# A change to a kernel

A Trainium2 kernel in raw Bass. Each change is traced through the code before it is run; then its result is given, and at the end why.

## The inputs

From the reference program:

~~~python
kernel_name = 'mk_recurrent_d1_jaxref_r4_1ce301'
~~~

The reference program's inputs, by name, type and shape:

~~~text
L0_attn_x: float32 [2, 2048, 256]
L0_attn_W_qkv: float32 [768, 256]
L0_attn_W_proj: float32 [256, 256]
L0_attn_b_proj: float32 [256]
L0_attn_ln_gamma: float32 [256]
L0_attn_ln_beta: float32 [256]
L0_attn_spatial_centers: float32 [256, 2]
L0_ffn_wqkv: float32 [2, 256, 1536]
L0_ffn_q_scale: float32 [2, 64]
L0_ffn_k_scale: float32 [2, 64]
L0_ffn_wo: float32 [2, 512, 256]
L0_ffn_ln_g: float32 [2, 256]
L0_ffn_ln_b: float32 [2, 256]
L0_ffn_w1: float32 [2, 256, 1364]
L0_ffn_b1: float32 [2, 1364]
L0_ffn_w2: float32 [2, 682, 256]
L0_ffn_b2: float32 [2, 256]
~~~

## The kernel

This version passes the check below. Parts that the changes do not touch are left out, as marked.

~~~python
from contextlib import ExitStack
import numpy as np
import concourse.bass as bass
from concourse import mybir
P = 128
F32 = mybir.dt.float32
BF16 = mybir.dt.bfloat16
ALU = mybir.AluOpType
ACT = mybir.ActivationFunctionType
AX = mybir.AxisListType
RMAX = bass.bass_isa.ReduceOp.max
BANK = 512
B, N, D = 2, 2048, 256
T = B * N
HEADS, HD = 16, 16
SCALE = float(HD) ** -0.5
PTS = 256
LN_EPS = 1e-5
CHUNK = 512
NCHUNK = T // CHUNK
JT = CHUNK // P
NMB = 2 * D // P
QC = N // CHUNK
KB = N // P
STEPS = B * QC * KB
GROUPS = B * QC
PARTS = 3
TERM_ROWS = 6 * HD
SHIFT_ROWS = 2
CT = 32
AUG = TERM_ROWS + SHIFT_ROWS
LEAD = KB + 10
MSTEP = 13
PRING = 16
SRING = 3
ST_USES = STEPS + GROUPS
PAIRS = STEPS // 2
PV_USES = KB // 4 * 2
PVH = GROUPS * PV_USES
VW = 32
LAYERS = 2
WINDOW = 128
NWIN = N // WINDOW
LH, LD = 8, 64
COLS = 64
INNER = LH * LD
PAIR = P // LD
NPAIR = LH // PAIR
HID = int(D * 4 * 2 / 3)
HB = 6
FULL = HID // P
REST = HID - FULL * P
SHARED = 2 * FULL
SHARED_ROWS = 64 + REST
PLAIN_SPOT = ((2, 0), (2, 1), (3, 0), (3, 1), (3, 2))
U_WAITS = {0: 2, 2: 3, 3: 4, 4: 6}
HIDDEN_COLS = SHARED * P + SHARED_ROWS
QK_SCALE = 8.0
NORM_MIN = 1e-12
MASKED = 1e25
ITEMS = LAYERS * B
DIST_MIN = 1e-6
BIAS_STRENGTH = 0.1
PV_PLAN = {10: (0, 0, 0), 12: (0, 0, 1), 14: (0, 4, 0), 0: (-1, 4, 1),
           2: (-1, 8, 0), 4: (-1, 8, 1), 6: (-1, 12, 0), 7: (-1, 12, 1)}
HALF = CHUNK // 2
SUMS_STEP = 7
FIRST_STEP = 9
def build(nc, x, wqkT, wvT, wpT, b_proj, gamma, beta, centers, centersT, wqkv, qk_gain, qk_gain_swapped, rotary,
          wo, ln_gain, ln_bias, w1, b1, w2, b2, out):
    xT_dram = nc.dram_tensor("xT_scratch", (2, P, T), F32, kind="Internal").ap()
    q_dram = nc.dram_tensor("q_parts", (HEADS, HD, PARTS, T), BF16, kind="Internal").ap()
    k_dram = nc.dram_tensor("k_parts", (HEADS, HD, PARTS, T), BF16, kind="Internal").ap()
    res_dram = nc.dram_tensor("res_scratch", (T, D), F32, kind="Internal").ap()
    acc_dram = nc.dram_tensor("acc_scratch", (B, HEADS, P, N), F32, kind="Internal").ap()
    with ExitStack() as top:
        def sem(name):
            return top.enter_context(nc.semaphore(name))
        banks = top.enter_context(nc.psum_tensor("banks", [P, 8, BANK], F32))
        def keep(name, shape, dt):
            return top.enter_context(nc.sbuf_tensor(name, shape, dt))
        ident = keep("ident", [P, P], F32)
        identb = keep("identb", [P, P], BF16)
        wqkv_sb = keep("wqkv_sb", [P, LAYERS, 2, 3 * INNER], F32)
        w1_sb = keep("w1_sb", [P, LAYERS, 2, HIDDEN_COLS], F32)
        w2_sb = keep("w2_sb", [P, LAYERS, HB, D], F32)
        wp_sb = keep("wp_sb", [P, 2, D], F32)
        b1_sb = keep("b1_sb", [P, LAYERS, SHARED + 1], F32)
        b2_sb = keep("b2_sb", [P, LAYERS, 2], F32)
        lng_sb = keep("lng_sb", [P, LAYERS, 2], F32)
        lnb_sb = keep("lnb_sb", [P, LAYERS, 2], F32)
        gains = keep("gains", [P, LAYERS, 4, LD], F32)
        early = ExitStack()
        def sb(name, shape, dt):
            return early.enter_context(nc.sbuf_tensor(name, shape, dt))
        wqk_sb = sb("wqk_sb", [P, 2, 2 * D], F32)
        wv_sb = sb("wv_sb", [P, 2, D], F32)
        gamma_sb = sb("gamma_sb", [P, D], F32)
        beta_sb = sb("beta_sb", [P, D], F32)
        bproj_sb = sb("bproj_sb", [P, D], F32)
        crow = sb("crow", [P, 2, PTS], F32)
        ccol = sb("ccol", [P, 3, 2], F32)
        dist = sb("dist", [P, 3, PTS], F32)
        dtmp = sb("dtmp", [P, 3, PTS], F32)
        bias_exp = sb("bias_exp", [P, 3, PTS], F32)
        dmax = sb("dmax", [P, 8], F32)
        v_all = sb("v_all", [P, T // P, D], F32)
        q_aug = sb("q_aug", [P, B, N], BF16)
        k_aug = sb("k_aug", [P, B, N], BF16)
        v_cur = sb("v_cur", [P, B, KB, VW], F32)
        pair_max = sb("pair_max", [P, 2, QC, 2], F32)
        row_max = sb("row_max", [P, QC], F32)
        shift = sb("shift", [P, QC, SHIFT_ROWS], BF16)
        phase1 = ExitStack()
        def pb(name, shape, dt):
            return phase1.enter_context(nc.sbuf_tensor(name, shape, dt))
        x_in = pb("x_in", [P, 2, JT, D], F32)
        xn = pb("xn", [P, 2, JT, D], F32)
        xn2 = pb("xn2", [P, JT, D], F32)
        xnT = pb("xnT", [P, 2, 2, CHUNK], F32)
        stats = pb("stats", [P, JT, 6], F32)
        total = pb("total", [P, JT, 2], F32)
        between = pb("between", [P, JT], F32)
        mean = pb("mean", [P, 2, JT], F32)
        variances = pb("variances", [P, 2, 2, JT], F32)
        roots = pb("roots", [P, 2, 2, JT], F32)
        rstd = pb("rstd", [P, 2, 2, JT], F32)
        ratio = pb("ratio", [P, 2, JT], F32)
        rest = pb("rest", [P, NMB, CHUNK], F32)
        parts = pb("parts", [P, NMB, PARTS, CHUNK], BF16)
        phase1.close()
        probs = sb("probs", [P, PRING, CHUNK], F32)
# ... lines 133 to 135 left out
        def fb(name, shape, dt=F32):
            return late.enter_context(nc.sbuf_tensor(name, shape, dt))
# ... lines 138 to 141 left out
        one = fb("one", [P, 1])
# ... lines 143 to 173 left out
        wo_sb = fb("wo_sb", [P, LAYERS, NPAIR, D])
        late.close()
        consts_in = sem("consts_in")
        dist_in = sem("dist_in")
        pool_const = sem("pool_const")
        minus_set = sem("minus_set")
        identb_set = sem("identb_set")
        dist_step = sem("dist_step")
        dist_sqrt = sem("dist_sqrt")
        dist_red = sem("dist_red")
        dist_scale = sem("dist_scale")
        dist_exp = sem("dist_exp")
        bias_ready = sem("bias_ready")
# ... lines 187 to 203 left out
        v_saved = sem("v_saved")
# ... lines 205 to 209 left out
        aug_loaded = [sem(f"aug_loaded{b}") for b in range(B)]
        v_copied = sem("v_copied")
        st_ready = sem("st_ready")
        smax_ready = sem("smax_ready")
        smax_read = sem("smax_read")
        max_step = sem("max_step")
        shift_ready = sem("shift_ready")
        shift_saved = sem("shift_saved")
        prob_ready = sem("prob_ready")
        bias_done = sem("bias_done")
        pv_done = sem("pv_done")
        acc_saved = sem("acc_saved")
        acc_stored = sem("acc_stored")
        phase1_end = sem("phase1_end")
# ... lines 224 to 291 left out
        def at(i, k, n=1, per=1):
            return i * (ITEMS * per) + (k * per + n)
        def parts_of(k):
            return (k // B) % LAYERS, k % B
        def lanes(b):
            return 4 * b
        def place(hh):
            return hh // 4 * 4 + hh % 2 * 2 + hh // 2 % 2
        def head_at(p):
            return p // 4 * 4 + p % 2 * 2 + p // 2 % 2
        def places(n):
            first = 0 if n == 0 else LH // 2
            return range(first, first + LH // 2)
        def is_final(k):
            return k % ITEMS >= ITEMS - B
        def final_of(i, k):
            return i * B + k % B
        def written_out():
            yield 0, 0, True
# ... lines 311 to 315 left out
        def chunks(engine):
            with engine.Fori(0, NCHUNK // 2 - 1) as it:
                for u in range(2):
                    yield it * 2 + u, it, u, True, True
            for u in range(2):
                yield NCHUNK - 2 + u, NCHUNK // 2 - 1, u, u == 0, False
        def ring(h, use):
            return (h * ST_USES + use) % SRING
        def use_of(step):
            return step + (step + KB - MSTEP - 1) // KB
        def turns():
            yield 0, range(FIRST_STEP), False
            for h in range(HEADS - 1):
                yield h, range(FIRST_STEP, FIRST_STEP + STEPS), False
            yield HEADS - 1, range(FIRST_STEP, STEPS + SUMS_STEP + 1), True
        block = top.enter_context(nc.Block())
        NCONST = 4
        AUG_LOADS = 16 * 12
        LN_STEPS = 6
        FF_WEIGHTS = 16 * 12
        @block.sync
        def _(sp):
            xv = x.rearrange("b (c j p) d -> (b c) p j d", p=P, j=JT)
            def load(c, half):
                sp.dma_start(x_in[:, half], xv[c]).then_inc(x_loaded[half], 16)
# ... lines 341 to 360 left out
            def load_aug(h, b):
                for dram, aug, first, single in ((q_dram, q_aug, 0, 0), (k_dram, k_aug, 1, 2)):
                    src = dram[bass.ds(h, 1), :, :, b * N:(b + 1) * N][0].rearrange("d s t -> s d t")
                    for row, part, n in ((0, first, 2), (2, single, 1), (3, 0, 3)):
                        for s_ in range(n):
                            sp.dma_start(aug[(row + s_) * HD:(row + s_ + 1) * HD, b, :], src[part + s_]
                                         ).then_inc(aug_loaded[b], 16)
# ... lines 368 to 405 left out
            def load_weights(group):
                if group == 0:
                    sp.dma_start(wqkv_sb[:], wqkv.rearrange("l (k p) e -> p l k e", p=P)).then_inc(ff_weights, 16)
                elif group == 2:
                    sp.dma_start(w1_sb[:], w1.rearrange("l (k p) e -> p l k e", p=P)).then_inc(ff_weights, 16)
                elif group == 4:
                    sp.dma_start(w2_sb[:], w2.rearrange("l (j p) e -> p l j e", p=P)).then_inc(ff_weights, 16)
                    sp.dma_start(wp_sb[:], wpT.rearrange("(k p) e -> p k e", p=P)).then_inc(ff_weights, 16)
                elif group == 5:
                    sp.dma_start(b1_sb[:], b1).then_inc(ff_weights, 16)
                    sp.dma_start(b2_sb[:], b2).then_inc(ff_weights, 16)
                    sp.dma_start(lng_sb[:], ln_gain).then_inc(ff_weights, 16)
                    sp.dma_start(lnb_sb[:], ln_bias).then_inc(ff_weights, 16)
                elif group == 6:
                    for k, src in ((0, qk_gain), (1, qk_gain_swapped)):
                        for l in range(LAYERS):
                            sp.dma_start(gains[:, l, k::2, :], src[l].partition_broadcast(P)
                                         ).then_inc(ff_weights, 16)
            def store_sums(h, group):
                b, qc = group // QC, group % QC
                sp.wait_ge(acc_saved, h * GROUPS + (group + 2))
                sp.dma_start(acc_dram[b, bass.ds(h, 1), :, qc * CHUNK:(qc + 1) * CHUNK][0], acc_sb[:]
                             ).then_inc(acc_stored, 16)
            def load_window(w, b):
                sp.dma_start(xT[:, 0, b, :, 1:], xT_dram[:, :, bass.ds(w * WINDOW + b * N, WINDOW)]
                             .rearrange("k p t -> p k t")).then_inc(x_window[b], 16)
            def heads():
                yield 0, 1
                with nc.sync.Fori(1, HEADS - 1) as h:
                    yield h, nc.sync.snap(h + 1)
            for h, next_head in heads():
                for group in range(GROUPS):
                    if isinstance(h, int):
                        load_weights(group)
                    if group == QC - 1:
                        sp.wait_ge(st_ready, h * ST_USES + (STEPS // 2 + GROUPS // 2 + 1))
                        load_aug(next_head, 0)
                    if group == GROUPS - 1:
                        sp.wait_ge(st_ready, h * ST_USES + (ST_USES + 1))
                        load_aug(next_head, 1)
                    store_sums(h, group)
            for group in range(GROUPS):
                store_sums(HEADS - 1, group)
                if group == QC - 1:
                    for b in range(B):
                        load_window(0, b)
                    sp.dma_start(tables[:], rotary[0]).then_inc(tables_in, 16)
            for b in range(B):
                sp.wait_ge(aug_loaded[b], AUG_LOADS * HEADS)
            sp.wait_ge(acc_stored, 16 * HEADS * GROUPS + 16)
            sp.wait_ge(phase2_end, 4)
            sp.dma_start(wo_sb[:], wo.rearrange("l (k p) e -> p l k e", p=P)).then_inc(wo_in, 16)
# ... lines 458 to 466 left out
            def load_finals(i):
                for b in range(B):
                    sp.wait_ge(result_stored[b], i * 16 + 16)
                    sp.dma_start(x_win[:, b], x[b, bass.ds(i * WINDOW, WINDOW), :]).then_inc(final_in[b], 16)
                    sp.dma_start(res_win[:, b], res_dram[bass.ds(i * WINDOW + b * N, WINDOW), :]).then_inc(final_in[b], 16)
            def store(i, b):
                sp.wait_ge(result_ready, i * B + (b + 1))
                sp.dma_start(out[b, bass.ds(i * WINDOW, WINDOW), :], s_win[:, b]).then_inc(result_stored[b], 16)
# ... lines 475 to 502 left out
        def _(pool):
            nc.gpsimd.memset(ident[:], 0.0).then_inc(pool_const, 1)
            pool.wait_ge(pool_const, 1)
            nc.gpsimd.affine_select(out=ident[:], in_=ident[:], compare_op=ALU.not_equal, fill=1.0, base=0,
                                    pattern=[[-1, P]], channel_multiplier=1).then_inc(pool_const, 1)
            nc.gpsimd.memset(v_cur[:], 0.0).then_inc(v_copied, 1)
            pool.wait_ge(v_copied, 1)
            nc.gpsimd.memset(v_cur[:, :, :, HD:VW], 1.0).then_inc(v_copied, 1)
            pool.wait_ge(v_copied, 2)
            nc.gpsimd.memset(k_aug[TERM_ROWS:AUG], -1.0).then_inc(minus_set, 1)
            pool.wait_ge(minus_set, 1)
            pool.wait_ge(consts_in, 16 * NCONST)
            nc.gpsimd.tensor_tensor(beta_sb[:], beta_sb[:], bproj_sb[:], ALU.add).then_inc(res_step, 1)
            for c, it, u, ahead, ahead2 in chunks(nc.gpsimd):
                for mb in range(NMB):
                    if mb == 1:
                        pool.wait_ge(res_step, 1)
                        pool.wait_ge(xn2_ready, c + 1)
                        nc.gpsimd.tensor_tensor(xn2[:], xn2[:], beta_sb[:].unsqueeze(1).to_broadcast([P, JT, D]),
                                                ALU.add).then_inc(res_ready, 1)
                    pool.wait_ge(part2, c * NMB + (mb + 1))
                    nc.gpsimd.tensor_tensor(parts[:, mb, 2 if mb < 2 else 0], rest[:, mb], parts[:, mb, 1],
                                            ALU.subtract).then_inc(part3, 1)
                if not ahead2 and not ahead:
                    pool.wait_ge(dist_red, 1)
                    nc.gpsimd.partition_all_reduce(dmax[:, 1:2], dmax[:, 0:1], P, RMAX).then_inc(dist_red, 1)
            pool.wait_ge(v_copied, 2)
            pool.wait_ge(v_saved, NCHUNK + 1)
            def copy_values(h, b):
                nc.gpsimd.tensor_copy(v_cur[:, b, :, 0:HD],
                                      v_all[:, b * KB:(b + 1) * KB, bass.ds(h * HD, HD)]).then_inc(v_copied, 1)
            def apply_bias(h, b):
                for kb in range(3):
                    step = b * QC * KB + kb
                    pool.wait_ge(prob_ready, h * STEPS + (step + 2))
                    rows = P if kb < 2 else 1
                    tile = probs[0:rows, step % PRING, 1:PTS + 1]
                    nc.gpsimd.tensor_tensor(tile, tile, bias_exp[0:rows, kb, :], ALU.mult).then_inc(bias_done, 1)
            def split_max(h, group):
                pool.wait_ge(smax_read, h * PAIRS + ((group + 1) * (PAIRS // GROUPS) + 2))
                pool.wait_ge(shift_saved, h * GROUPS + group)
                for q in range(QC):
                    last = nc.gpsimd.tensor_scalar(row_max[:, q:q + 1], pair_max[:, group % 2, q, 0:1],
                                                   pair_max[:, group % 2, q, 1:2], None, ALU.max)
                last.then_inc(max_step, 1)
                pool.wait_ge(max_step, h * (2 * GROUPS) + (2 * group + 1))
                nc.gpsimd.tensor_copy(shift[:, :, 0], row_max[:]).then_inc(max_step, 1)
                pool.wait_ge(max_step, h * (2 * GROUPS) + (2 * group + 2))
                nc.gpsimd.tensor_tensor(shift[:, :, 1], row_max[:], shift[:, :, 0], ALU.subtract).then_inc(shift_ready, 1)
            def serve_head(h, next_head):
                apply_bias(h, 0)
                split_max(h, 1)
                pool.wait_ge(pv_done, h * PVH + 1)
                copy_values(h, 1)
                for group in range(2, QC + 1):
                    split_max(h, group)
                apply_bias(h, 1)
                if next_head is not None:
                    pool.wait_ge(pv_done, h * PVH + (PVH // 2 + 1))
                    copy_values(next_head, 0)
                for group in range(QC + 1, GROUPS + (next_head is not None)):
                    split_max(h, group)
            copy_values(0, 0)
            pool.wait_ge(bias_ready, 1)
            for h in range(HEADS):
                serve_head(h, h + 1 if h + 1 < HEADS else None)
            pool.wait_ge(bias_done, HEADS * 6)
            nc.gpsimd.memset(xT[:, 1], 0.0).then_inc(ff_const, 1)
            nc.gpsimd.memset(xT[:, 0, :, :, 0:1], 0.0).then_inc(ff_const, 1)
            nc.gpsimd.memset(x1T[:], 0.0).then_inc(ff_const, 1)
            nc.gpsimd.memset(half_power[:], -0.5).then_inc(ff_const, 1)
            nc.gpsimd.memset(one[:], 1.0).then_inc(ff_const, 1)
            nc.gpsimd.memset(mask_prev[:], 0.0).then_inc(ff_const, 1)
            nc.gpsimd.memset(mask[:, 0:WINDOW], MASKED).then_inc(ff_const, 1)
# ... lines 577 to 583 left out
            def rotary_table(l):
                nc.gpsimd.tensor_tensor(tab[:, l], tables[:], gains[:, l], ALU.mult).then_inc(tab_ready, 1)
# ... lines 586 to 596 left out
            def move(dst, src):
                shape = src.shape
                ones = one[:]
                while len(ones.shape) < len(shape):
                    ones = ones.unsqueeze(1)
                return nc.gpsimd.tensor_tensor(dst, src, ones.to_broadcast(shape), ALU.mult)
            def invert_norms(i, k, sums, first, last):
                b = k % B
                norm = norms[:, b, first:last]
                pool.wait_ge(norm_sums, at(i, k, sums, 4))
                nc.gpsimd.tensor_tensor(norm, norm, half_power[:, 0:last - first], ALU.pow).then_inc(inv_norms, 1)
            def invert_k(i, k):
                invert_norms(i, k, 2, LH, 2 * LH)
            def invert_q(i, k, n):
                invert_norms(i, k, 4, n * (LH // 2), (n + 1) * (LH // 2))
# ... lines 612 to 618 left out
            def carry_keys(i, k):
                l, b = parts_of(k)
                pool.wait_ge(scores_done, at(i, k, 2, 2))
                move(kT[:, l, b, :, 0:WINDOW], kT[:, l, b, :, WINDOW:]).then_inc(k_carried, 1)
            def widen_sums(i, k):
                b = k % B
                pool.wait_ge(inv_rows, at(i, k))
                nc.gpsimd.tensor_tensor(oT[:, b].rearrange("p j (r d) -> p (j r) d", d=LD),
                                        row_sums[:, b].unsqueeze(2).to_broadcast([P, LH, LD]),
                                        one[:].unsqueeze(1).to_broadcast([P, LH, LD]), ALU.mult).then_inc(widened, 1)
            def invert_deviation(i, k):
                b = k % B
                pool.wait_ge(var_done, at(i, k))
                nc.gpsimd.tensor_tensor(fmv[:, b, 1:2], fmv[:, b, 1:2], half_power[:, 0:1],
                                        ALU.pow).then_inc(rstd_done, 1)
            def carry_inputs(i, k):
                l, b = parts_of(k)
                pool.wait_ge(x1_ready, at(i, k))
                move(xT[:, l, b, :, 0:1], xT[:, l, b, :, WINDOW:]).then_inc(x_carried, 1)
            def carry_values(i, k):
                l, b = parts_of(k)
                pool.wait_ge(o_done, at(i, k))
                move(vw[:, l, b, 0], vw[:, l, b, 1]).then_inc(v_carried, 1)
            def carry_hidden(i, k):
                l, b = parts_of(k)
                pool.wait_ge(h_done, at(i, k))
                move(x1T[:, l, b, :, 0:1], x1T[:, l, b, :, WINDOW:]).then_inc(x1_carried, 1)
            def next_table(i, k):
                pool.wait_ge(q_crossed, at(i, k + 1))
                pool.wait_ge(tables_in, i * 16 + (16 * (k // ITEMS) + 32))
                rotary_table(k // B % LAYERS)
# ... lines 650 to 702 left out
        def _(act):
            nc.scalar.sem_inc(v_saved, 1)
            def root(c, u):
                act.wait_ge(ln_var, c + 1)
                nc.scalar.activation(roots[:, u], variances[:, u], ACT.Sqrt).then_inc(ln_sqrt, 1)
            def keep_xT(c, u):
                act.wait_ge(xT_done, c + 1)
                nc.scalar.copy(xnT[:, u], banks[:, 0:2, :]).then_inc(xnT_ready, 1)
            def first_part(c, mb):
                act.wait_ge(parts_stored[mb], c * 16 + 16)
                act.wait_ge(qk_done, c * NMB + (mb + 1))
                nc.scalar.copy(parts[:, mb, 0 if mb < 2 else 2], banks[:, 2 + mb, :]).then_inc(part1, 1)
            def second_part(c, mb):
                act.wait_ge(rest_ready, (c + 1) * NMB + (mb + 1))
                nc.scalar.copy(parts[:, mb, 1], rest[:, mb]).then_inc(part2, 1)
            root(0, 0)
            keep_xT(0, 0)
            root(1, 1)
            for c, it, u, ahead, ahead2 in chunks(nc.scalar):
# ... lines 722 to 736 left out
                    root(c + 2, u)
                second_part(c, 3)
                act.wait_ge(v_done, c + 2)
                nc.scalar.copy(v_all[:, bass.ds(c * JT, JT), :],
                               banks[:, 6:8, :].rearrange("p a (j d) -> p (a j) d", d=D)).then_inc(v_saved, 1)
            act.wait_ge(phase1_end, 1)
            def save_shift(group, bank):
                b, qc = (group // QC) % B, group % QC
                nc.scalar.copy(q_aug[TERM_ROWS:AUG, b, qc * CHUNK:(qc + 1) * CHUNK],
                               banks[TERM_ROWS:AUG, bank, 0:CHUNK // 2].bitcast(BF16)).then_inc(shift_saved, 1)
            def save_sums(h, group):
                act.wait_ge(pv_done, h * PVH + ((group + 1) * PV_USES + 1))
                act.wait_ge(acc_stored, (h * GROUPS + group) * 16 + 16)
                nc.scalar.copy(acc_sb[:], banks[:, 3, :]).then_inc(acc_saved, 1)
            nc.scalar.sem_inc(prob_ready, 1)
            nc.scalar.sem_inc(acc_saved, 1)
            act.wait_ge(st_ready, 1)
            save_shift(0, 0)
            act.wait_ge(dist_scale, 1)
            nc.scalar.activation(bias_exp[:], dist[:], ACT.Exp, scale=dmax[:, 4:5]).then_inc(dist_exp, 1)
            for h, steps, ends in turns():
                for step in steps:
                    group, kb, use = step // KB, step % KB, use_of(step)
                    if ends and step >= STEPS:
                        if step == STEPS + SUMS_STEP:
                            save_sums(h, group - 1)
                        continue
                    act.wait_ge(st_ready, h * ST_USES + (use + 2 - (ends and step > STEPS - KB + MSTEP)))
                    act.wait_ge(pv_done, h * PVH + (1 if step < PRING else (step - PRING) // 4 * 2 + 3))
                    nc.scalar.activation(probs[:, step % PRING, :], banks[:, ring(h, use), :], ACT.Exp,
                                         scale=SCALE).then_inc(prob_ready, 1)
                    if kb == MSTEP and not (ends and group + 1 == GROUPS):
                        act.wait_ge(st_ready, h * ST_USES + (use + 3))
                        save_shift(group + 1, ring(h, use + 1))
                    if kb == SUMS_STEP and group > 0:
                        save_sums(h, group - 1)
            act.wait_ge(acc_saved, HEADS * GROUPS + 1)
            act.wait_ge(prob_ready, HEADS * STEPS + 1)
            act.wait_ge(shift_saved, HEADS * GROUPS)
            nc.scalar.sem_inc(phase2_end, 1)
            act.wait_ge(phase2_end, 4)
            act.wait_ge(ff_const, 10)
            act.wait_ge(ff_weights, FF_WEIGHTS)
            nc.scalar.sem_inc(y_kept, B)
            def square(i, k, n):
                b = k % B
                act.wait_ge(qk_ready, at(i, k, 2 - n, 2))
                if n == 0:
                    act.wait_ge(q_crossed, at(i, k))
                nc.scalar.activation(squares[:, b, n], banks[:, lanes(b) + n, :], ACT.Square).then_inc(squares_done, 1)
            def keep_v(i, k):
                l, b = parts_of(k)
                act.wait_ge(v_ready, at(i, k))
                act.wait_ge(v_carried, at(i, k))
                nc.scalar.copy(vw[:, l, b, 1], banks[:, lanes(b) + 3, :]).then_inc(v_kept, 1)
            def keep_q(i, k):
                b = k % B
                act.wait_ge(qkT_done, at(i, k))
                nc.scalar.copy(qT[:, b].rearrange("p j (r t) -> p r j t", r=2),
                               banks[:, lanes(b) + 1:lanes(b) + 3, D:2 * D]
                               .rearrange("p r (j t) -> p r j t", t=LD)).then_inc(qT_kept, 1)
# ... lines 798 to 823 left out
            def keep_spread(i, k):
                b = k % B
                act.wait_ge(spread_done, at(i, k))
                nc.scalar.copy(oT[:, b], banks[:, lanes(b) + 2, :]).then_inc(spread_kept, 1)
            def keep_normed(i, k):
                l, b = parts_of(k)
# ... lines 830 to 847 left out
            def keep_branch(i, k):
                b = k % B
                act.wait_ge(y_done, final_of(i, k) + 1)
                nc.scalar.activation(silu[:, b], banks[:, lanes(b) + 2, 0:D], ACT.Tanh, scale=0.5).then_inc(tanh_done, 1)
                nc.scalar.mul(y_tok[:, b], banks[:, lanes(b) + 2, 0:D], 0.5).then_inc(y_kept, 1)
# ... lines 853 to 878 left out
        def _(dve):
            def norm_stats(c, u):
                for j in range(JT):
                    last = nc.vector.bn_stats(stats[:, j, :], x_in[:, u, j, :])
                last.then_inc(ln_step, 1)
# ... lines 884 to 907 left out
            def residual(c, u):
                dve.wait_ge(res_stored, c * 16 + 16)
                dve.wait_ge(ln_step, c * LN_STEPS + 6)
                dve.wait_ge(xn_ready, c + 1)
                for j in range(JT):
                    last = nc.vector.scalar_tensor_tensor(xn2[:, j, :], xn[:, u, j, :], ratio[:, u, j:j + 1],
                                                          gamma_sb[:], ALU.mult, ALU.mult)
                last.then_inc(xn2_ready, 1)
            def split_rest(c, mb):
                dve.wait_ge(part1, c * NMB + (mb + 1))
                nc.vector.tensor_tensor(rest[:, mb], banks[:, 2 + mb, :], parts[:, mb, 0 if mb < 2 else 2],
                                        ALU.subtract).then_inc(rest_ready, 1)
            nc.vector.sem_inc(rest_ready, NMB)
            dve.wait_ge(pool_const, 2)
            nc.vector.tensor_copy(identb[:], ident[:]).then_inc(identb_set, 1)
            for u in range(2):
                dve.wait_ge(x_loaded[u], 16)
                norm_stats(u, u)
                norm_variance(u, u)
                norm_apply(u, u)
            dve.wait_ge(consts_in, 16 * NCONST)
            for c, it, u, ahead, ahead2 in chunks(nc.vector):
                split_rest(c, 0)
                residual(c, u)
                if not ahead:
                    dve.wait_ge(dist_step, 3)
                    nc.vector.tensor_tensor(dist[:], dist[:], dtmp[:], ALU.add).then_inc(dist_step, 2)
# ... lines 935 to 958 left out
            def max_pair(h, t):
                group, q, half = t // (PAIRS // GROUPS), (t // 2) % QC, t % 2
                if t % (PAIRS // GROUPS) == 0 and h * GROUPS + group >= 2:
                    dve.wait_ge(max_step, 2 * (h * GROUPS + group - 2) + 1)
                dve.wait_ge(smax_ready, h * PAIRS + (t + 1))
                nc.vector.tensor_reduce(pair_max[:, group % 2, q, half:half + 1],
                                        banks[:, 4 + 2 * (t % 2):6 + 2 * (t % 2), :],
                                        AX.XY, ALU.max).then_inc(smax_read, 1)
            def first_shift():
                dve.wait_ge(smax_read, PAIRS // GROUPS + 2)
                nc.vector.tensor_tensor(row_max[:], pair_max[:, 0, :, 0], pair_max[:, 0, :, 1], ALU.max
                                        ).then_inc(max_step, 1)
                dve.wait_ge(max_step, 1)
                nc.vector.tensor_copy(shift[:, :, 0], row_max[:]).then_inc(max_step, 1)
                dve.wait_ge(max_step, 2)
                nc.vector.tensor_tensor(shift[:, :, 1], row_max[:], shift[:, :, 0], ALU.subtract).then_inc(shift_ready, 1)
            nc.vector.sem_inc(smax_read, 2)
            for t in range(PAIRS // GROUPS):
                max_pair(0, t)
            first_shift()
            dve.wait_ge(dist_red, 2)
            nc.vector.tensor_scalar(dmax[:, 2:3], dmax[:, 1:2], DIST_MIN, None, ALU.max).then_inc(dist_step, 1)
            nc.vector.tensor_scalar(dmax[:, 3:4], dmax[:, 1:2], DIST_MIN, -BIAS_STRENGTH, ALU.is_gt,
                                    ALU.mult).then_inc(dist_step, 1)
            dve.wait_ge(dist_step, 7)
            nc.vector.reciprocal(dmax[:, 5:6], dmax[:, 2:3]).then_inc(dist_step, 1)
            dve.wait_ge(dist_step, 8)
            nc.vector.tensor_tensor(dmax[:, 4:5], dmax[:, 5:6], dmax[:, 3:4], ALU.mult).then_inc(dist_scale, 1)
            for t in range(PAIRS // GROUPS, LEAD // 2):
                max_pair(0, t)
            dve.wait_ge(dist_exp, 1)
            nc.vector.memset(bias_exp[0:1, 0, :], 1.0).then_inc(bias_ready, 1)
            for h, steps, ends in turns():
                for step in steps:
                    tile = step + LEAD
                    if ends and tile >= STEPS:
                        continue
                    if tile % 2 == 1:
                        max_pair(h, tile // 2)
            dve.wait_ge(smax_read, HEADS * PAIRS + 2)
            nc.vector.sem_inc(phase2_end, 1)
            dve.wait_ge(phase2_end, 4)
            dve.wait_ge(ff_const, 10)
            dve.wait_ge(ff_weights, FF_WEIGHTS)
            nc.vector.sem_inc(sum_ready, B)
            nc.vector.sem_inc(x2_ready, B)
# ... lines 1005 to 1031 left out
            def turn_k(i, k):
                b = k % B
                dve.wait_ge(k_crossed, at(i, k))
                nc.vector.tensor_tensor(turned[:, b, 1], turned[:, b, 1], crossed[:, b, 1], ALU.add).then_inc(k_added, 1)
# ... lines 1036 to 1065 left out
            def invert_rows(i, k):
                b = k % B
                dve.wait_ge(rows_added, at(i, k))
                dve.wait_ge(exp_done, at(i, k, 2, 2))
                nc.vector.reciprocal(row_sums[:, b], row_sums[:, b]).then_inc(inv_rows, 1)
# ... lines 1071 to 1119 left out
            def invert_heads(i, k):
                b = k % B
                dve.wait_ge(heads_added, final_of(i, k) + 1)
                inverse = heads_win[:, b, 1, :, 0, :]
                nc.vector.reciprocal(inverse, inverse).then_inc(heads_inv, 1)
# ... lines 1125 to 1178 left out
        def _(pe):
            pe.wait_ge(pool_const, 2)
            nc.tensor.sem_inc(v_done, 1)
            def transpose_x(c, u):
# ... lines 1183 to 1213 left out
            pe.wait_ge(v_saved, NCHUNK + 1)
            def max_tile(before, t):
                pair, b, q, kq = t // 2, (t // (QC * KB)) % B, (t // (N // BANK)) % KB, t % (N // BANK)
                if t % 2 == 0:
                    pe.wait_ge(smax_read, before + (pair + 1))
                for m in range(0, P, CT):
                    last = nc.tensor.matmul(banks[m:m + CT, 4 + t % 4, :],
                                            q_aug[0:TERM_ROWS, b, q * P + m:q * P + m + CT],
                                            k_aug[0:TERM_ROWS, b, kq * BANK:(kq + 1) * BANK], start=True, stop=True)
                if t % 2 == 1:
                    last.then_inc(smax_ready, 1)
            def bank_free(h, use):
                if h * ST_USES + use < SRING:
                    return
                if use < SRING:
                    h, use = h - 1, use + ST_USES
                group, kb = divmod(use - SRING, KB + 1)
                if kb == MSTEP + 1:
                    pe.wait_ge(shift_saved, h * GROUPS + (group + 2))
                else:
                    pe.wait_ge(prob_ready, h * STEPS + (group * KB + kb - (kb > MSTEP) + 2))
            def shift_rows(h, group, use):
                pe.wait_ge(shift_ready, h * GROUPS + (group + 1))
                bank_free(h, use)
                if h == 0 and group == 0:
                    pe.wait_ge(identb_set, 1)
                for j in range(JT):
                    last = nc.tensor.transpose(
                        banks[TERM_ROWS:AUG, ring(h, use), j * P // 2:(j + 1) * P // 2].bitcast(BF16),
                        shift[:, j, :], identb[:])
                last.then_inc(st_ready, 1)
            def scores_to_exp(h, step):
                group, kb, use = step // KB, step % KB, use_of(step)
                b, qc = (group // QC) % B, group % QC
                if kb == 0:
                    pe.wait_ge(shift_saved, h * GROUPS + (group + 1))
                bank_free(h, use)
                for m in range(0, P, CT):
                    last = nc.tensor.matmul(banks[m:m + CT, ring(h, use), :],
                                            k_aug[0:AUG, b, kb * P + m:kb * P + m + CT],
                                            q_aug[0:AUG, b, qc * CHUNK:(qc + 1) * CHUNK], start=True, stop=True)
                last.then_inc(st_ready, 1)
            def weighted(h, group, first, half):
                b = group // QC
                if first == 0 and half == 0:
                    pe.wait_ge(acc_saved, h * GROUPS + (group + 1))
                    pe.wait_ge(v_copied, h * 2 + (3 + b))
                    if group % QC == 0:
                        pe.wait_ge(bias_done, h * 6 + (b * 3 + 3))
                if half == 0:
                    pe.wait_ge(prob_ready, h * STEPS + (group * KB + first + 5))
                cols = slice(half * HALF, (half + 1) * HALF)
                for g in range(4):
                    last = nc.tensor.matmul(banks[CT * g:CT * g + VW, 3, cols], v_cur[:, b, first + g, :],
                                            probs[:, (group * KB + first + g) % PRING, cols],
                                            start=(first == 0 and half == 0), stop=(first == KB - 4),
                                            skip_group_check=True)
                last.then_inc(pv_done, 1)
            nc.tensor.sem_inc(pv_done, 1)
            pe.wait_ge(aug_loaded[0], AUG_LOADS)
            for t in range(KB):
                max_tile(0, t)
            shift_rows(0, 0, 0)
            for t in range(KB, LEAD):
                max_tile(0, t)
            pe.wait_ge(minus_set, 1)
            for h, steps, ends in turns():
                for step in steps:
                    group, kb = step // KB, step % KB
                    if not (ends and step >= STEPS):
                        scores_to_exp(h, step)
                    ago, first, half = PV_PLAN.get(kb, (-2 * GROUPS, 0, 0))
                    if group + ago >= 0:
                        weighted(h, group + ago, first, half)
                    pair = (step + LEAD) // 2
                    if step % 2 == 1 and not (ends and pair >= PAIRS):
                        if pair == PAIRS // 2:
                            pe.wait_ge(aug_loaded[1], h * AUG_LOADS + AUG_LOADS)
                        if pair == PAIRS:
                            pe.wait_ge(aug_loaded[0], h * AUG_LOADS + 2 * AUG_LOADS)
                        for t in (2 * pair, 2 * pair + 1):
                            max_tile(h * PAIRS, t)
                    if kb == MSTEP and not (ends and group + 1 >= GROUPS):
                        shift_rows(h, group + 1, use_of(step) + 1)
            pe.wait_ge(pv_done, HEADS * PVH + 1)
            nc.tensor.sem_inc(phase2_end, 1)
            pe.wait_ge(prob_ready, HEADS * STEPS + 1)
            pe.wait_ge(acc_saved, HEADS * GROUPS + 1)
            pe.wait_ge(smax_read, HEADS * PAIRS + 2)
            pe.wait_ge(ff_const, 10)
            pe.wait_ge(ff_weights, FF_WEIGHTS)
            def in_halves(out, stationary, moving, start, stop):
                cols = stationary.shape[-1]
                for first in range(0, cols, COLS):
                    size = min(COLS, cols - first)
                    last = nc.tensor.matmul(out[first:first + size], stationary[:, first:first + size], moving,
                                            start=start, stop=stop)
                return last
# ... lines 1312 to 1325 left out
            def project_v(i, k):
# ... lines 1327 to 1332 left out
                last.then_inc(v_ready, 1)
            def turn_rows(b, at_col, tile):
                for r in range(2):
                    rows = slice(r * LD, (r + 1) * LD)
# ... lines 1337 to 1497 left out
_INS = {
# ... lines 1499 to 1532 left out
def swapped(a):
    return np.concatenate([a[..., LD // 2:], a[..., :LD // 2]], axis=-1)
def by_block(a, blocks, size):
    return a.reshape(a.shape[0], blocks, size).transpose(2, 0, 1)
def hidden_columns(a):
    plain, gates = a[..., :HID], a[..., HID:]
    gap = np.zeros(a.shape[:-1] + (64 - REST,), dtype=a.dtype)
    return np.concatenate([plain[..., :FULL * P], gates[..., :FULL * P], plain[..., FULL * P:], gap,
                           gates[..., FULL * P:]], axis=-1)
def hidden_rows(a):
    columns = hidden_columns(a)
    padded = np.pad(columns, ((0, 0), (0, (SHARED + 1) * P - HIDDEN_COLS)))
    return by_block(padded, SHARED + 1, P)
def kernel(**inputs):
# ... lines 1547 to 1552 left out
    for name, lay in _INS.items():
        a = _np.ascontiguousarray(lay(inputs))
        arrays[f"in_{name}"] = a
        args.append(nc.dram_tensor(f"in_{name}", a.shape, _mybir.dt.from_np(a.dtype), kind="ExternalInput").ap())
    out = nc.dram_tensor("out_0", (B, N, D), F32, kind="ExternalOutput").ap()
# ... lines 1558 to 1561 left out
~~~

## The check

Each version is built for the chip and then run in the instruction-level simulator with its race detector on. The run must end, and the outputs must be finite and agree with the reference within bounds. A version can fail by a data race, a semaphore race, a deadlock, NaN or inf, wrong values, a read of memory that it has not written, or a refusal by the build. The simulator fills memory that was never written with NaN and refuses most reads of bytes that still belong to an earlier tile. The race detector takes semaphore waits and drains, with what follows from them, as order. Queue order serves between TensorE's matmuls and transposes, except in the row-tile case below; on another engine it does not order a compute instruction's write after an earlier compute instruction's read, whatever the distance. It also counts as data races, when nothing orders them, two engines on one PSUM bank and 32-partition quadrant, reads included; two matmuls from different row tiles of one tiling mode into one bank and quadrant; and two Pool instructions in which different Q7 cores both read or both write the same 16 partitions, the cores being counted from each operand's start partition. A wait on an engine's compute instruction covers its earlier compute instructions. Most reads of SBUF or PSUM bytes last written under another tensor's name are refused, padding included.

## Change 1, to the kernel above

~~~diff
--- before.py
+++ after.py
@@ -30,10 +30,9 @@
 CT = 32
 AUG = TERM_ROWS + SHIFT_ROWS
 LEAD = KB + 10
-MSTEP = 13
+TURN = 32
 PRING = 16
 SRING = 3
-ST_USES = STEPS + GROUPS
 PAIRS = STEPS // 2
 PV_USES = KB // 4 * 2
 PVH = GROUPS * PV_USES
@@ -80,7 +79,6 @@
         def keep(name, shape, dt):
             return top.enter_context(nc.sbuf_tensor(name, shape, dt))
         ident = keep("ident", [P, P], F32)
-        identb = keep("identb", [P, P], BF16)
         wqkv_sb = keep("wqkv_sb", [P, LAYERS, 2, 3 * INNER], F32)
         w1_sb = keep("w1_sb", [P, LAYERS, 2, HIDDEN_COLS], F32)
         w2_sb = keep("w2_sb", [P, LAYERS, HB, D], F32)
@@ -110,7 +108,8 @@
         v_cur = sb("v_cur", [P, B, KB, VW], F32)
         pair_max = sb("pair_max", [P, 2, QC, 2], F32)
         row_max = sb("row_max", [P, QC], F32)
-        shift = sb("shift", [P, QC, SHIFT_ROWS], BF16)
+        shift = sb("shift", [P, QC, TURN], BF16)
+        shift_rows = sb("shift_rows", [P, QC, TURN], BF16)
         phase1 = ExitStack()
         def pb(name, shape, dt):
             return phase1.enter_context(nc.sbuf_tensor(name, shape, dt))
@@ -177,7 +176,7 @@
         dist_in = sem("dist_in")
         pool_const = sem("pool_const")
         minus_set = sem("minus_set")
-        identb_set = sem("identb_set")
+        shift_zeroed = sem("shift_zeroed")
         dist_step = sem("dist_step")
         dist_sqrt = sem("dist_sqrt")
         dist_red = sem("dist_red")
@@ -214,6 +213,7 @@
         smax_read = sem("smax_read")
         max_step = sem("max_step")
         shift_ready = sem("shift_ready")
+        shift_turned = sem("shift_turned")
         shift_saved = sem("shift_saved")
         prob_ready = sem("prob_ready")
         bias_done = sem("bias_done")
@@ -319,10 +319,8 @@
                     yield it * 2 + u, it, u, True, True
             for u in range(2):
                 yield NCHUNK - 2 + u, NCHUNK // 2 - 1, u, u == 0, False
-        def ring(h, use):
-            return (h * ST_USES + use) % SRING
-        def use_of(step):
-            return step + (step + KB - MSTEP - 1) // KB
+        def ring(h, step):
+            return (h * STEPS + step) % SRING
         def turns():
             yield 0, range(FIRST_STEP), False
             for h in range(HEADS - 1):
@@ -438,10 +436,10 @@
                     if isinstance(h, int):
                         load_weights(group)
                     if group == QC - 1:
-                        sp.wait_ge(st_ready, h * ST_USES + (STEPS // 2 + GROUPS // 2 + 1))
+                        sp.wait_ge(st_ready, h * STEPS + STEPS // 2)
                         load_aug(next_head, 0)
                     if group == GROUPS - 1:
-                        sp.wait_ge(st_ready, h * ST_USES + (ST_USES + 1))
+                        sp.wait_ge(st_ready, h * STEPS + STEPS)
                         load_aug(next_head, 1)
                     store_sums(h, group)
             for group in range(GROUPS):
@@ -511,6 +509,8 @@
             pool.wait_ge(v_copied, 2)
             nc.gpsimd.memset(k_aug[TERM_ROWS:AUG], -1.0).then_inc(minus_set, 1)
             pool.wait_ge(minus_set, 1)
+            nc.gpsimd.memset(shift[:], 0.0).then_inc(shift_zeroed, 1)
+            pool.wait_ge(shift_zeroed, 1)
             pool.wait_ge(consts_in, 16 * NCONST)
             nc.gpsimd.tensor_tensor(beta_sb[:], beta_sb[:], bproj_sb[:], ALU.add).then_inc(res_step, 1)
             for c, it, u, ahead, ahead2 in chunks(nc.gpsimd):
@@ -539,9 +539,8 @@
                     tile = probs[0:rows, step % PRING, 1:PTS + 1]
                     nc.gpsimd.tensor_tensor(tile, tile, bias_exp[0:rows, kb, :], ALU.mult).then_inc(bias_done, 1)
             def split_max(h, group):
-                pool.wait_ge(smax_read, h * PAIRS + ((group + 1) * (PAIRS // GROUPS) + 2))
-                pool.wait_ge(shift_saved, h * GROUPS + group)
                 for q in range(QC):
+                    pool.wait_ge(smax_read, h * PAIRS + (group * (PAIRS // GROUPS) + 2 * (q + 1) + 2))
                     last = nc.gpsimd.tensor_scalar(row_max[:, q:q + 1], pair_max[:, group % 2, q, 0:1],
                                                    pair_max[:, group % 2, q, 1:2], None, ALU.max)
                 last.then_inc(max_step, 1)
@@ -549,6 +548,15 @@
                 nc.gpsimd.tensor_copy(shift[:, :, 0], row_max[:]).then_inc(max_step, 1)
                 pool.wait_ge(max_step, h * (2 * GROUPS) + (2 * group + 2))
                 nc.gpsimd.tensor_tensor(shift[:, :, 1], row_max[:], shift[:, :, 0], ALU.subtract).then_inc(shift_ready, 1)
+                save_shift(h, group)
+            def save_shift(h, group):
+                b, qc = (group // QC) % B, group % QC
+                cols = q_aug[TERM_ROWS:AUG, b, qc * CHUNK:(qc + 1) * CHUNK].rearrange("s (j g c) -> s j g c", j=JT,
+                                                                                      c=TURN)
+                pool.wait_ge(shift_turned, h * GROUPS + (group + 1))
+                for g in range(P // TURN):
+                    last = nc.gpsimd.tensor_copy(cols[:, :, g, :], shift_rows[g * TURN:g * TURN + SHIFT_ROWS])
+                last.then_inc(shift_saved, 1)
             def serve_head(h, next_head):
                 apply_bias(h, 0)
                 split_max(h, 1)
@@ -563,10 +571,12 @@
                 for group in range(QC + 1, GROUPS + (next_head is not None)):
                     split_max(h, group)
             copy_values(0, 0)
+            save_shift(0, 0)
             pool.wait_ge(bias_ready, 1)
             for h in range(HEADS):
                 serve_head(h, h + 1 if h + 1 < HEADS else None)
             pool.wait_ge(bias_done, HEADS * 6)
+            pool.wait_ge(shift_saved, HEADS * GROUPS)
             nc.gpsimd.memset(xT[:, 1], 0.0).then_inc(ff_const, 1)
             nc.gpsimd.memset(xT[:, 0, :, :, 0:1], 0.0).then_inc(ff_const, 1)
             nc.gpsimd.memset(x1T[:], 0.0).then_inc(ff_const, 1)
@@ -740,39 +750,29 @@
                 nc.scalar.copy(v_all[:, bass.ds(c * JT, JT), :],
                                banks[:, 6:8, :].rearrange("p a (j d) -> p (a j) d", d=D)).then_inc(v_saved, 1)
             act.wait_ge(phase1_end, 1)
-            def save_shift(group, bank):
-                b, qc = (group // QC) % B, group % QC
-                nc.scalar.copy(q_aug[TERM_ROWS:AUG, b, qc * CHUNK:(qc + 1) * CHUNK],
-                               banks[TERM_ROWS:AUG, bank, 0:CHUNK // 2].bitcast(BF16)).then_inc(shift_saved, 1)
             def save_sums(h, group):
                 act.wait_ge(pv_done, h * PVH + ((group + 1) * PV_USES + 1))
                 act.wait_ge(acc_stored, (h * GROUPS + group) * 16 + 16)
                 nc.scalar.copy(acc_sb[:], banks[:, 3, :]).then_inc(acc_saved, 1)
             nc.scalar.sem_inc(prob_ready, 1)
             nc.scalar.sem_inc(acc_saved, 1)
-            act.wait_ge(st_ready, 1)
-            save_shift(0, 0)
             act.wait_ge(dist_scale, 1)
             nc.scalar.activation(bias_exp[:], dist[:], ACT.Exp, scale=dmax[:, 4:5]).then_inc(dist_exp, 1)
             for h, steps, ends in turns():
                 for step in steps:
-                    group, kb, use = step // KB, step % KB, use_of(step)
+                    group, kb = step // KB, step % KB
                     if ends and step >= STEPS:
                         if step == STEPS + SUMS_STEP:
                             save_sums(h, group - 1)
                         continue
-                    act.wait_ge(st_ready, h * ST_USES + (use + 2 - (ends and step > STEPS - KB + MSTEP)))
+                    act.wait_ge(st_ready, h * STEPS + (step + 1))
                     act.wait_ge(pv_done, h * PVH + (1 if step < PRING else (step - PRING) // 4 * 2 + 3))
-                    nc.scalar.activation(probs[:, step % PRING, :], banks[:, ring(h, use), :], ACT.Exp,
+                    nc.scalar.activation(probs[:, step % PRING, :], banks[:, ring(h, step), :], ACT.Exp,
                                          scale=SCALE).then_inc(prob_ready, 1)
-                    if kb == MSTEP and not (ends and group + 1 == GROUPS):
-                        act.wait_ge(st_ready, h * ST_USES + (use + 3))
-                        save_shift(group + 1, ring(h, use + 1))
                     if kb == SUMS_STEP and group > 0:
                         save_sums(h, group - 1)
             act.wait_ge(acc_saved, HEADS * GROUPS + 1)
             act.wait_ge(prob_ready, HEADS * STEPS + 1)
-            act.wait_ge(shift_saved, HEADS * GROUPS)
             nc.scalar.sem_inc(phase2_end, 1)
             act.wait_ge(phase2_end, 4)
             act.wait_ge(ff_const, 10)
@@ -918,8 +918,6 @@
                 nc.vector.tensor_tensor(rest[:, mb], banks[:, 2 + mb, :], parts[:, mb, 0 if mb < 2 else 2],
                                         ALU.subtract).then_inc(rest_ready, 1)
             nc.vector.sem_inc(rest_ready, NMB)
-            dve.wait_ge(pool_const, 2)
-            nc.vector.tensor_copy(identb[:], ident[:]).then_inc(identb_set, 1)
             for u in range(2):
                 dve.wait_ge(x_loaded[u], 16)
                 norm_stats(u, u)
@@ -969,13 +967,21 @@
                 nc.vector.tensor_tensor(row_max[:], pair_max[:, 0, :, 0], pair_max[:, 0, :, 1], ALU.max
                                         ).then_inc(max_step, 1)
                 dve.wait_ge(max_step, 1)
+                dve.wait_ge(shift_zeroed, 1)
                 nc.vector.tensor_copy(shift[:, :, 0], row_max[:]).then_inc(max_step, 1)
                 dve.wait_ge(max_step, 2)
                 nc.vector.tensor_tensor(shift[:, :, 1], row_max[:], shift[:, :, 0], ALU.subtract).then_inc(shift_ready, 1)
+            def turn_shift(h, group):
+                dve.wait_ge(shift_ready, h * GROUPS + (group + 1))
+                if h * GROUPS + group > 0:
+                    dve.wait_ge(shift_saved, h * GROUPS + group)
+                nc.vector.transpose(shift_rows[:].rearrange("p j c -> p (j c)"),
+                                    shift[:].rearrange("p j c -> p (j c)")).then_inc(shift_turned, 1)
             nc.vector.sem_inc(smax_read, 2)
             for t in range(PAIRS // GROUPS):
                 max_pair(0, t)
             first_shift()
+            turn_shift(0, 0)
             dve.wait_ge(dist_red, 2)
             nc.vector.tensor_scalar(dmax[:, 2:3], dmax[:, 1:2], DIST_MIN, None, ALU.max).then_inc(dist_step, 1)
             nc.vector.tensor_scalar(dmax[:, 3:4], dmax[:, 1:2], DIST_MIN, -BIAS_STRENGTH, ALU.is_gt,
@@ -991,10 +997,12 @@
             for h, steps, ends in turns():
                 for step in steps:
                     tile = step + LEAD
-                    if ends and tile >= STEPS:
+                    if tile % 2 == 0 or ends and tile > STEPS + 1:
                         continue
-                    if tile % 2 == 1:
+                    if not (ends and tile >= STEPS):
                         max_pair(h, tile // 2)
+                    if tile // 2 % (PAIRS // GROUPS) == 0:
+                        turn_shift(h, tile // 2 // (PAIRS // GROUPS) - 1)
             dve.wait_ge(smax_read, HEADS * PAIRS + 2)
             nc.vector.sem_inc(phase2_end, 1)
             dve.wait_ge(phase2_end, 4)
@@ -1222,34 +1230,15 @@
                                             k_aug[0:TERM_ROWS, b, kq * BANK:(kq + 1) * BANK], start=True, stop=True)
                 if t % 2 == 1:
                     last.then_inc(smax_ready, 1)
-            def bank_free(h, use):
-                if h * ST_USES + use < SRING:
-                    return
-                if use < SRING:
-                    h, use = h - 1, use + ST_USES
-                group, kb = divmod(use - SRING, KB + 1)
-                if kb == MSTEP + 1:
-                    pe.wait_ge(shift_saved, h * GROUPS + (group + 2))
-                else:
-                    pe.wait_ge(prob_ready, h * STEPS + (group * KB + kb - (kb > MSTEP) + 2))
-            def shift_rows(h, group, use):
-                pe.wait_ge(shift_ready, h * GROUPS + (group + 1))
-                bank_free(h, use)
-                if h == 0 and group == 0:
-                    pe.wait_ge(identb_set, 1)
-                for j in range(JT):
-                    last = nc.tensor.transpose(
-                        banks[TERM_ROWS:AUG, ring(h, use), j * P // 2:(j + 1) * P // 2].bitcast(BF16),
-                        shift[:, j, :], identb[:])
-                last.then_inc(st_ready, 1)
             def scores_to_exp(h, step):
-                group, kb, use = step // KB, step % KB, use_of(step)
+                group, kb = step // KB, step % KB
                 b, qc = (group // QC) % B, group % QC
                 if kb == 0:
                     pe.wait_ge(shift_saved, h * GROUPS + (group + 1))
-                bank_free(h, use)
+                if h * STEPS + step >= SRING:
+                    pe.wait_ge(prob_ready, h * STEPS + (step - SRING + 2))
                 for m in range(0, P, CT):
-                    last = nc.tensor.matmul(banks[m:m + CT, ring(h, use), :],
+                    last = nc.tensor.matmul(banks[m:m + CT, ring(h, step), :],
                                             k_aug[0:AUG, b, kb * P + m:kb * P + m + CT],
                                             q_aug[0:AUG, b, qc * CHUNK:(qc + 1) * CHUNK], start=True, stop=True)
                 last.then_inc(st_ready, 1)
@@ -1271,10 +1260,7 @@
                 last.then_inc(pv_done, 1)
             nc.tensor.sem_inc(pv_done, 1)
             pe.wait_ge(aug_loaded[0], AUG_LOADS)
-            for t in range(KB):
-                max_tile(0, t)
-            shift_rows(0, 0, 0)
-            for t in range(KB, LEAD):
+            for t in range(LEAD):
                 max_tile(0, t)
             pe.wait_ge(minus_set, 1)
             for h, steps, ends in turns():
@@ -1293,8 +1279,6 @@
                             pe.wait_ge(aug_loaded[0], h * AUG_LOADS + 2 * AUG_LOADS)
                         for t in (2 * pair, 2 * pair + 1):
                             max_tile(h * PAIRS, t)
-                    if kb == MSTEP and not (ends and group + 1 >= GROUPS):
-                        shift_rows(h, group + 1, use_of(step) + 1)
             pe.wait_ge(pv_done, HEADS * PVH + 1)
             nc.tensor.sem_inc(phase2_end, 1)
             pe.wait_ge(prob_ready, HEADS * STEPS + 1)
~~~

### Trace

1. The hunks, in order.
- Constants: `MSTEP` and `ST_USES` go, `TURN = 32` comes.
- `identb` is removed.
- `shift` widens to [128, 4, 32] bf16, and `shift_rows` is new with the same shape.
- Semaphores: `identb_set` becomes `shift_zeroed`, and `shift_turned` is new.
- `ring` indexes banks 0 to 2 by step, and `use_of` goes.
- The SP waits on `st_ready` are recounted with `STEPS`.
- Pool zeroes `shift`.
- `split_max` waits on `smax_read` per `q` and drops its `shift_saved` wait.
- A Pool `save_shift` copies `shift_rows` into rows 96:98 of `q_aug`, with a first call `save_shift(0, 0)` and a final `shift_saved` wait.
- ACT loses `save_shift` and its `shift_saved` wait, and its `st_ready` wait is recounted.
- DVE loses the `identb` copy, waits on `shift_zeroed`, gains `turn_shift`, and its loop filter changes.
- PE loses `bank_free` and `shift_rows`, and gains a `prob_ready` wait.

2. Constants: STEPS 128, GROUPS 8, PAIRS 64, pairs per group 8, LEAD 26, TERM_ROWS 96. The sizes of the changed SBUF tensors add up to 512 − 16 − 256 = 240 bytes per partition more. No other use of `identb` is printed, and the PE functions that are left out are not guessed at.

3. Do the `st_ready` counts agree? Only `scores_to_exp` increments it now, so step s of head h leaves 128h + s + 1.
- ACT waits for exactly that value.
- SP waits for 128h + 64, the last score step of batch 0, and for 128h + 128. The last `max_tile` on batch 0 (pair 31) is issued at step 37 and on batch 1 (pair 63) at step 101, so both waits cover them.
- `load_aug` writes rows 0:96 only, apart from rows 96:98.
- Bank reuse: `prob_ready` starts at 1, so the exp of global step s − 3 leaves s − 1. PE waits `step - SRING + 2`, which is s − 1. At step 3 that is 2, the exp of step 0 on bank 0. The wait is exact.

4. Does every group get one transpose? `turn_shift(0, 0)` is explicit.
- The first turn has tiles 26 to 34, and tile 33 gives pair 16, hence group 1.
- A middle turn has tiles 35 to 162. Odd tiles 49, 65, …, 161 give pairs 24 to 80, hence groups 2 to 9 of that head.
- The last turn (h = 15) has tiles 35 to 161. Tile 129 is not above `STEPS + 1`, skips `max_pair` and turns group 7.
- The total is 2 + 15·8 + 6 = 128. Pool saves 1 + 15·8 + 7 = 128, matching `HEADS * GROUPS`.

5. Is there a wait cycle? Take G = 8h + group.
- `turn_shift(G)` follows `max_pair(8G + 8)`, whose tiles PE issues at global step 16G − 9, before its wait for `shift_saved` ≥ G + 1 at step 16G.
- Pool's `split_max(G)` needs `smax_read` ≥ 8G + 10, which is pair 8G + 7, earlier on DVE.
- The Pool waits in between are met earlier on PE. `apply_bias(h, 1)` needs step 66 and precedes group 5 (step 80). `pv_done` ≥ 33 comes at step 71.
- While DVE blocks in `turn_shift`, PE's next `smax_read` waits stall only until Pool finishes, and Pool needs nothing later from PE. No cycle appears.

6. Is `shift` ordered without the dropped `shift_saved` wait? `split_max(G + 1)` rewrites `shift`, which transpose G reads. Pool has already run `pool.wait_ge(shift_turned, h * GROUPS + (group + 1))` inside `save_shift(G)`, and that covers the transpose. For group 1, `save_shift(0, 0)` supplies the wait. The same wait covers the earlier reads of `row_max`, through `shift_ready`. Columns 2:32 are written by the memset, which `dve.wait_ge(shift_zeroed, 1)` orders before `first_shift` writes.

7. `shift_rows` and `q_aug`.
- The transpose writes all of `shift_rows` before any read, and it waits `shift_saved` ≥ G before overwriting.
- Are the `q_aug` columns still being read by group G − 8's score matmuls? `split_max(G)` waits on pairs that PE issues after step 16(G − 8) + 15, and a wait on a later matmul covers earlier ones.
- PE reads the new rows only after `shift_saved` ≥ G + 1.
- `pair_max` reuse keeps its `max_step` wait.

8. Layout. The Trainium skill, VectorE: DVE Perf Modes, states that the DVE transposes 32×32 blocks independently. So `shift_rows[32g + s, j, c]` equals `shift[32g + c, j, s]`, the query at j·128 + 32g + c. That matches `"s (j g c) -> s j g c"`. The operands are bf16 in SBUF, 128 × 128, with one input. The copies start at partitions 0, 32, 64 and 96 and write from partition 96. The Trainium skill does not say whether a Pool copy may have different start partitions for input and output, so a refusal is possible but not shown.

9. Neighbours on Pool: the four copies in `save_shift` have no wait between them, and only `last` increments.
- All four write partitions 96:98 of `q_aug`, at disjoint columns. Counted from the output's start partition, each write is core 0, so the writers are the same core.
- They read `shift_rows` partitions 0:2, 32:34, 64:66 and 96:98, four different 16-partition groups. No two of them read the same one.

10. Do the copies meet full-width Pool instructions? The Trainium skill, GPSIMD Engine Reference, warns that consecutive Pool instructions are no barrier between cores. In a 128-partition instruction, partitions 96:112 belong to core 6, while a copy starting at 96 counts as core 0.
- Before `save_shift(0, 0)` stands `copy_values(0, 0)`, which writes `v_cur` and reads `v_all` on all partitions and increments `v_copied` to 3.
- The only wait between them is `shift_turned` ≥ 1. That follows from `first_shift`, `smax_read` and PE's `max_tile`, none of which waits on `v_copied` ≥ 3. PE takes that wait only in `weighted`, at step 10, after `shift_saved` ≥ 1.
- So core 6 writes partitions 96:112 in `copy_values` while core 0 writes 96:98 in the first copy, with nothing ordering them.
- The reads meet in the same way: core 2 reads 32:48 of `v_all` and core 0 reads 32:34 of `shift_rows`.
- The bytes differ, but the rule is stated in partitions. By its wording this is a data race on every schedule.

11. After the copies the pattern repeats.
- `apply_bias(0, 0)` is closed: `prob_ready` follows a score matmul that waited on `shift_saved`.
- In `split_max(G + 1)`, the first `tensor_scalar` waits only on pair 8G + 9. PE issues that pair at step 16G − 7, before its `shift_saved` wait, and Pool never waits on its own `shift_saved` there. It writes `row_max` on all 128 partitions, unordered against the copies of group G.
- `copy_values(h, 1)` after `save_shift(h, 1)` waits only on `pv_done`.

12. Weighing. Counts, layout and byte-level ordering close. A build refusal of the partition-shifting Pool copy would come first but is unsupported by the printed lines. The first fault that follows from them is the unordered pair `copy_values(0, 0)` and `save_shift(0, 0)`, then the pair in step 11. The doubt is whether the core rule needs overlapping bytes or the same tensor, in which case the run would pass. The forecast is a data race between Pool instructions.

Verdict before the run: it fails with a data race (chance of passing: 40 in 100).

### Result

The version failed with a data race.

~~~text
RaceCondition: Serialization hazard (Pool instruction with Q7 core 6 writing SBUF partitions 96-111 then Pool instruction with Q7 core 0 writing SBUF partitions 96-111): the earlier instruction is Pool instruction #55 and engine Pool is only synchronized with Pool instructions through #47 when the current instruction issues; two Q7 cores both reading, or both writing, the same 16 SBUF partitions at the same time can corrupt data and hang the Pool engine (seen on trn2 hardware). Make the Pool engine wait for the earlier instruction's completion before it issues the current one.
Earlier instruction:
I-860 :  PL TensorCopy wait:S[v_saved]>=9 out=[dt.float32@v_cur_set:[[1024, 128], [32, 16], [1, 16]]] in=[dt.float32@v_all_set:[[8192, 128], [256, 16], [1, 16]]]  update:S[v_copied]++1
Current instruction:
I-862 :  PL TensorCopy wait:S[shift_turned]>=1 out=[dt.bfloat16@q_aug_set+393216:[[4096, 2], [128, 4], [1, 32]]] in=[dt.bfloat16@shift_rows_set:[[128, 2], [1, 128]]] 
~~~

## Trying a fix

Steps 10 and 11 found this. Pool instruction #55 is `copy_values(0, 0)` (core 6); the current one is the first copy of `save_shift(0, 0)` (core 0). Pool needs its own `v_copied` count before that call and its own `shift_saved` count after every `save_shift`.

~~~diff
--- before.py
+++ after.py
@@ -558,4 +558,5 @@
                     last = nc.gpsimd.tensor_copy(cols[:, :, g, :], shift_rows[g * TURN:g * TURN + SHIFT_ROWS])
                 last.then_inc(shift_saved, 1)
+                pool.wait_ge(shift_saved, h * GROUPS + (group + 1))
             def serve_head(h, next_head):
                 apply_bias(h, 0)
@@ -572,4 +573,5 @@
                     split_max(h, group)
             copy_values(0, 0)
+            pool.wait_ge(v_copied, 3)
             save_shift(0, 0)
             pool.wait_ge(bias_ready, 1)
~~~

The two memsets and `copy_values(0, 0)` bring `v_copied` to 3. Later saves follow `shift_ready`, which `shift_turned` already covers. The new trailing count equals the saves issued, G + 1, so Pool waits only on itself and no cycle appears. A pass is expected. The main remaining risk is a hidden fault in the final phase, where left-out lines decide how the late tensors overlap the moved early ones. Chance of passing: 84 in 100.

The patched version passed the check.

The run confirms that both waits together pass the check; the patched version was not run on a chip. The patch cures the fault. No run tested the trailing `shift_saved` wait alone, but the code supports it. It repeats order already present where `apply_bias` follows a save, and makes the final `shift_saved` wait redundant. It gives up the overlap of the copies with the next Pool instruction and no part of the change.

## Why change 1 failed

The rule comes from the check and the message: two Q7 cores may not both write, or both read, the same 16 partitions unordered, even in different tensors.

In the original kernel ScalarE wrote these `q_aug` rows, so this pair did not exist. The one earlier Pool write that starts at partition 96, the memset of `k_aug[TERM_ROWS:AUG]`, is fenced by waits on `v_copied` and `minus_set`.

The message reports corruption and hangs on trn2.

The trace in hindsight. Step 10 decided it, with the missing `v_copied` ≥ 3 wait.

Step 11 is partly false: "unordered against the copies of group G" does not hold when G is a multiple of 4. There `apply_bias` stands between, and its `prob_ready` wait follows a score matmul that waited for `shift_saved` ≥ G + 1. By the code the claim holds for the other groups below 127, though no run reported such a pair; group 127 has no next `split_max`.

Step 5's "follows `max_pair(8G + 8)`" is false for G = 0, which follows pair 7, and for G = 127, where that call is skipped.

The failing run settles two doubts: the build accepts the partition-shifting Pool copy (step 8), and the core rule needs neither overlapping bytes nor one tensor (step 12). The pass of the patched version bears out the counts and layout that steps 3 to 8 traced. Step 2's remark on `identb` rested on printed lines only.

To carry over. When a change adds or moves a Pool instruction, compare it with the earlier and later Pool instructions that no wait orders against it. Count the cores of each operand from its own start partition. Where different cores both read, or both write, the same 16 partitions, the pair needs a completion wait, direct or through another engine's waits, or an explicit drain between them, even when the tensors differ.
